# A change to a kernel

A Trainium2 kernel in Tile. Each change is traced through the code before it is run; then its result is given, and at the end why.

## The inputs

From the reference program:

~~~python
kernel_name = 'mk_flamingo_gated_d2_seqx_r8_f2ac7b'
~~~

The reference program's inputs, by name, type and shape:

~~~text
x: float32 [64, 128, 128]
ctx_1024: float32 [64, 77, 128]
g_xattn: float32 [2]
g_ffn: float32 [2]
L0_xattn_fm_w: float32 [8, 8]
L0_xattn_fm_b: float32 [8]
L0_xattn_fc_w: float32 [128, 256]
L0_xattn_fc_b: float32 [128]
L0_ffn_router_w: float32 [8, 128]
L0_ffn_actor_w1: float32 [50, 128]
L0_ffn_actor_b1: float32 [50]
L0_ffn_actor_w2: float32 [6, 50]
L0_ffn_actor_b2: float32 [6]
L0_ffn_gate_w: float32 [8, 336, 128]
L0_ffn_up_w: float32 [8, 336, 128]
L0_ffn_down_w: float32 [8, 128, 336]
L1_xattn_Wq: float32 [128, 128]
L1_xattn_bq: float32 [128]
L1_xattn_Wk: float32 [128, 128]
L1_xattn_bk: float32 [128]
L1_xattn_Wv: float32 [128, 128]
L1_xattn_bv: float32 [128]
L1_xattn_Wo: float32 [128, 128]
L1_xattn_bo: float32 [128]
L1_xattn_rel_key_table: float32 [257, 8]
L1_xattn_rel_value_table: float32 [257, 8]
L1_ffn_Wg: float32 [128, 8]
L1_ffn_W1: float32 [8, 128, 256]
L1_ffn_W2: float32 [8, 256, 128]
~~~

## The kernel

This version passes the check below. Parts that the changes do not touch are left out, as marked.

~~~python
import itertools
import math
from contextlib import ExitStack
import concourse.bass as bass
import concourse.tile as tile
from concourse import mybir
from concourse.masks import make_identity
from concourse._compat import with_exitstack
F32 = mybir.dt.float32
F32R = mybir.dt.float32r
BF16 = mybir.dt.bfloat16
AF = mybir.ActivationFunctionType
ALU = mybir.AluOpType
AX = mybir.AxisListType
PSUM = bass.MemoryType.PSUM
DRAM = bass.MemoryType.DRAM
B, S, D = 64, 128, 128
KL = 77
NH = 16
HD = 8
E = 8
INTER = 336
NEG = 2688 // 128
H1 = 256
AH = 50
NU = 2
UT = NU * S
UK = NU * KL
GT = 2 * UT
EPS = 1e-5
GC = math.sqrt(0.044715)
NLEFT = (INTER - 256) * E // 128
ELEFT = 3
def weave(tc, streams):
# ... lines 35 to 37 left out
    while todo:
        t = min(todo, key=lambda x: (x[0], x[1]))
        try:
            if t[4]:
                with tc.high_priority(offset=t[4]):
                    next(t[2])
            else:
                next(t[2])
            t[0] += t[3]
# ... lines 47 to 49 left out
PLAN = dict(
    out=(0, 0.2, 2000),
    wei=(0, 0.7, 0),
    max=(0.2, 0.95, 1000),
    fea=(0.2, 0.6, 1000),
    out1=(0.08, 0.32, 600),
    att1=(0, 0.45, 0),
    rel1=(0.55, 0.95, 0),
    relT=(0.6, 0.9, 500),
    relL=(0.5, 0.8, 500),
    prj1=(0.2, 0.55, 0),
    t0=(0, 1.1, 0),
    t1=(0, 1.15, 0),
    attE=(0, 0.35, 500),
    tE=(0.1, 1.1, 0),
    prjT=(0, 0.55, 1000),
    attL=(0.1, 0.4, 500),
    prjL=(0.2, 0.3, 500),
    rt0=(0.1, 1, 500),
    rt1=(0.3, 0.4, 1000),
)
class Spare:
    def __init__(self, pool, bufs):
        self.pool, self.bufs = pool, bufs
    def tile(self, shape, dt, tag, name):
        return self.pool.tile(shape, dt, tag="gu", bufs=self.bufs, name=name)
class Net:
    def __init__(self, ctx, tc, ins, out):
        self.ctx, self.tc, self.nc = ctx, tc, tc.nc
        self.i = ins
        self.out = out
    def layernorm(self, x, n, pool, w):
        nc = self.nc
        st = pool.tile([128, n, 6], F32, tag="ln_st" + w, bufs=2, name="ln_st")
        mv = pool.tile([128, n, 2], F32, tag="ln_mv" + w, bufs=2, name="ln_mv")
        for b in range(n):
            nc.vector.bn_stats(st[:, b, :], x[:, b, :])
        for b in range(n):
            nc.vector.bn_aggr(mv[:, b, :], st[:, b, :])
        rs = pool.tile([128, n], F32, tag="ln_rs" + w, bufs=2, name="ln_rs")
        nc.gpsimd.tensor_scalar(rs, mv[:, :, 1], EPS, None, ALU.add)
        nc.gpsimd.tensor_tensor(rs, rs, self.mhalf[:, :n], ALU.pow)
        xn = pool.tile([128, n, 128], F32, tag="ln_xn" + w, bufs=1, name="ln_xn")
        for b in range(n):
            self.ln_last = nc.vector.tensor_scalar(xn[:, b, :], x[:, b, :], mv[:, b, 0:1], rs[:, b : b + 1],
                                                   ALU.subtract, ALU.mult)
        return xn
    def split3(self, f, out3):
        nc = self.nc
        nc.vector.tensor_copy(out3[:, 0], f)
        nc.gpsimd.tensor_tensor(f, f, out3[:, 0], ALU.subtract)
        nc.vector.tensor_copy(out3[:, 1], f)
        nc.gpsimd.tensor_tensor(out3[:, 2], f, out3[:, 1], ALU.subtract)
    def stack_out(self, dq, dk, f3, nq):
        nc = self.nc
        for n, c, p in ((0, 3, 0), (3, 2, 1), (5, 1, 2)):
            nc.sync.dma_start(out=dq[n : n + c].rearrange("i p t -> p i t"),
                              in_=f3[:, p, :nq].unsqueeze(1).to_broadcast([128, c, nq]))
            nc.sync.dma_start(out=dk[n : n + c].rearrange("i p t -> p i t"), in_=f3[:, :c, nq:])
    def stack_q(self, dq, f3, nq):
        for n, c, p in ((0, 3, 0), (3, 2, 1), (5, 1, 2)):
            self.nc.sync.dma_start(out=dq[n : n + c].rearrange("i p t -> p i t"),
                                   in_=f3[:, p, :nq].unsqueeze(1).to_broadcast([128, c, nq]))
    def stack_k(self, dk, f3, nk):
        for n, c in ((0, 3), (3, 2), (5, 1)):
            self.nc.sync.dma_start(out=dk[n : n + c].rearrange("i p t -> p i t"), in_=f3[:, :c, :nk])
    def hilo(self, hi, lo, src):
        nc = self.nc
        nc.scalar.copy(hi, src)
        nc.vector.tensor_tensor(lo, src, hi.bitcast(F32), ALU.subtract)
    def mm3(self, ps, wh, wl, xh, xl, start=True, stop=True):
        nc = self.nc
        nc.tensor.matmul(ps, lhsT=wh, rhs=xh, start=start, stop=False)
        nc.tensor.matmul(ps, lhsT=wh, rhs=xl, start=False, stop=False)
        nc.tensor.matmul(ps, lhsT=wl, rhs=xh, start=False, stop=stop)
    def load_split(self, pool, stage, src, shape, name):
        nc = self.nc
        hi = pool.tile(shape, F32R, name=name + "_h", tag=name + "_h")
        lo = pool.tile(shape, F32R, name=name + "_l", tag=name + "_l")
        cols = shape[1]
        step = 512
        for c in range(0, cols, step):
            n = min(step, cols - c)
            st = stage.tile([128, step], F32, tag="t", bufs=3, name="wst")
            nc.sync.dma_start(out=st[:, :n], in_=src[:, c : c + n])
# ... lines 135 to 137 left out
    def bcast_row(self, pool, src, n, name):
        t = pool.tile([128, n], F32, name=name, tag=name)
        self.nc.sync.dma_start(out=t, in_=src.partition_broadcast(128))
        return t
    def setup(self):
        nc, tc, ctx = self.nc, self.tc, self.ctx
        c = self.cp = ctx.enter_context(tc.tile_pool(name="const", bufs=1))
        self.pending = None
        self.dp = ctx.enter_context(tc.tile_pool(name="dram", bufs=2, space=DRAM))
        self.ident = c.tile([128, 128], F32, name="ident", tag="ident")
        make_identity(nc, self.ident)
        self.identb = c.tile([128, 128], BF16, name="identb", tag="identb")
        nc.vector.tensor_copy(self.identb, self.ident)
        self.sel = c.tile([24, 8], BF16, name="sel", tag="sel")
        self.sel16 = c.tile([24, 8, 16], BF16, name="sel16", tag="sel16")
        self.sel32 = c.tile([24, 8], F32, name="sel32", tag="sel32")
        nc.vector.tensor_tensor(self.sel32, self.ident[:24, 0:8], self.ident[:24, 8:16], ALU.add)
        nc.vector.tensor_tensor(self.sel32, self.sel32, self.ident[:24, 16:24], ALU.add)
        nc.vector.tensor_copy(self.sel, self.sel32)
        nc.vector.tensor_copy(self.sel16, self.sel32.unsqueeze(2).to_broadcast([24, 8, 16]))
        self.mhalf = c.tile([128, 4], F32, name="mhalf", tag="mhalf")
        nc.gpsimd.memset(self.mhalf, -0.5)
        g = c.tile([128, 4], F32, name="gates", tag="gates")
        nc.sync.dma_start(out=g[:, 0:2], in_=self.i["g_xattn"].partition_broadcast(128))
        nc.sync.dma_start(out=g[:, 2:4], in_=self.i["g_ffn"].partition_broadcast(128))
        self.tg = c.tile([128, 4], F32, name="tgates", tag="tgates")
        nc.scalar.activation(self.tg, g, AF.Tanh)
        self.x2d = self.dp.tile([B // 4, 128, 4, 128], F32, name="x2d", tag="x2d", bufs=1)
        self.tri = c.tile([128, 8, 8], F32, name="tri", tag="tri")
# ... lines 167 to 169 left out
        self.after = c.tile([128, 8], F32, name="after", tag="after")
        for e in range(E):
            nc.gpsimd.memset(self.after[:, e : e + 1], float(E - 1 - e))
    def softmax_rank(self, pool, lg, n):
        nc = self.nc
        mx = pool.tile([128, n], F32, tag="r_mx", bufs=2, name="r_mx")
        nc.vector.tensor_reduce(mx, lg, AX.X, ALU.max)
        p = pool.tile([128, n, 8], F32, tag="r_p", bufs=2, name="r_p")
        nc.vector.tensor_tensor(p, lg, mx.unsqueeze(2).to_broadcast([128, n, 8]), ALU.subtract)
        nc.scalar.activation(p, p, AF.Exp)
        sm = pool.tile([128, n], F32, tag="r_sm", bufs=2, name="r_sm")
# ... lines 181 to 183 left out
        ge = pool.tile([128, n, 8, 8], F32, tag="r_ge", bufs=1, name="r_ge")
# ... lines 185 to 187 left out
        rk = pool.tile([128, n, 8], F32, tag="r_rk", bufs=2, name="r_rk")
        r2 = pool.tile([128, n, 8], F32, tag="r_r2", bufs=2, name="r_r2")
# ... lines 190 to 194 left out
    def l0_setup(self, c, w):
        nc, i = self.nc, self.i
        self.fmW = w.tile([128, 128], F32, name="fmW", tag="fmW")
        nc.sync.dma_start(out=self.fmW, in_=i["fm_blk"])
        self.fmb = w.tile([128, 2], F32, name="fmb", tag="fmb")
        nc.sync.dma_start(out=self.fmb[:, 0:1], in_=i["fm_b_rep"])
        nc.scalar.mul(self.fmb[:, 1:2], self.fmb[:, 0:1], -1.0)
        self.fcw = c.tile([128, 2, 128], F32, name="fcw", tag="fcw")
# ... lines 203 to 205 left out
        self.kst = []
        self.va = []
        for n in range(3):
            t = w.tile([99, NH, UK], BF16, name=f"kst{n}", tag=f"kst{n}")
            self.kst.append(t)
            v = w.tile([KL, NU, NH, 17], F32, name=f"va{n}", tag=f"va{n}")
            self.va.append(v)
    def l0_ffn_setup(self, w):
# ... lines 214 to 219 left out
        self.ab1 = w.tile([AH, 1], F32, name="ab1", tag="ab1")
        nc.sync.dma_start(out=self.ab1, in_=i["actor_b1"].unsqueeze(1))
        self.ab1c = w.tile([AH, 1], F32, name="ab1c", tag="ab1c")
        nc.scalar.mul(self.ab1c, self.ab1, GC)
        self.aw2 = w.tile([AH, 32], F32, name="aw2", tag="aw2")
        nc.sync.dma_start(out=self.aw2, in_=i["actor_w2T"])
        self.ab2 = self.bcast_row(w, i["actor_b2"], 6, "ab2")
        self.idx6 = w.tile([128, 6], F32, name="idx6", tag="idx6")
        for j in range(6):
            nc.gpsimd.memset(self.idx6[:, j : j + 1], float(j - 8))
    def l0_features(self, u, st):
# ... lines 231 to 233 left out
        kst, va = self.kst[u % 3], self.va[u % 3]
        xg = self.f0.tile([128, NU, 128], F32, tag="xg", bufs=4, name="xg")
        nc.sync.dma_start(out=xg, in_=i["x"][b0 : b0 + NU].rearrange("b p d -> p b d"))
        cg = a.tile([KL, NU, 128], F32, tag="cg", bufs=2, name="cg")
        nc.sync.dma_start(out=cg, in_=i["ctx_1024"][b0 : b0 + NU].rearrange("b p d -> p b d"))
        xn = self.layernorm(xg, NU, a, "a")
        nc.gpsimd.tensor_tensor(xg, xg, self.fcb.unsqueeze(1).to_broadcast([128, NU, 128]), ALU.add)
        NT = UT + UK
        pt = pm.tile([128, 512], F32, tag="misc", name="pt")
# ... lines 243 to 246 left out
        xT = a.tile([128, NT], F32, tag="xT", bufs=1, name="xT")
        nc.scalar.copy(xT, pt[:, :NT])
        yield
        pz = pm.tile([128, 512], F32, tag="misc", name="pz")
        nc.tensor.matmul(pz[:, :NT], lhsT=self.fmW, rhs=xT, start=True, stop=True)
        f = a.tile([128, 2 * NT], F32, tag="feat", bufs=1, name="feat")
# ... lines 253 to 261 left out
        for b in range(NU):
            pv = pm.tile([128, 512], F32, tag="misc", name="pv")
# ... lines 264 to 268 left out
        f3 = a.tile([128, 3, 2 * NT], BF16, tag="f3", bufs=1, name="f3")
# ... lines 270 to 272 left out
        dq = dp.tile([6, 128, 2 * UT], BF16, tag="dq", name="dq")
        dk = dp.tile([6, 128, 2 * UK], BF16, tag="dk", name="dk")
        self.stack_out(dq, dk, f3, 2 * UT)
        qst = a.tile([99, NH, UT], BF16, tag="qst", bufs=3, name="qst")
# ... lines 277 to 282 left out
    def l0_maxima(self, s):
        nc, a, pm, dp = self.nc, self.ap, self.pmisc, self.dp
        ps_s, qst, kst = self.pS, s["qst"], s["kst"]
        m = a.tile([128, NH, NU], F32, tag="mx", bufs=2, name="mx")
        banks = itertools.cycle(s["spare"][:2] + [ps_s])
        for b in range(NU):
            for h0, h1 in ((0, 6), (6, 11), (11, 16)):
                sp = next(banks).tile([128, 512], F32, tag="S", name="S")
# ... lines 291 to 297 left out
        pn = pm.tile([128, 512], F32, tag="misc", name="pn")
        NB = NH * NU
        nc.tensor.transpose(pn[:NB, :128], m.rearrange("p h b -> p (h b)"), self.ident)
        n3 = a.tile([NB, 3, 128], BF16, tag="n3", bufs=1, name="n3")
        nr = a.tile([NB, 128], F32, tag="nr", bufs=1, name="nr")
# ... lines 303 to 308 left out
    def l0_weighted(self, s):
        nc, a = self.nc, self.ap
        ps_t, qst, kst, va = self.pST, s["qst"], s["kst"], s["va"]
        av = a.tile([128, 4, NU, 128], F32, tag="av", bufs=1, name="av")
        vp = self.avp
        banks = itertools.cycle([ps_t] + s["spare"][2:])
        def weigh(b, hg, p):
            for j in range(4):
                nc.tensor.matmul(vp[32 * j : 32 * j + 17, hg, :], lhsT=va[:, b, 4 * j + hg, :],
                                 rhs=p[:, j, :], start=True, stop=True, tile_position=(0, 32 * j))
            if hg == 3:
                nc.scalar.copy(av[:, :, b, :], vp)
        last = None
        for b in range(NU):
            for hg in range(4):
                st = next(banks).tile([128, 4, 128], F32, tag="ST", name="ST")
                for j in range(4):
                    h = 4 * j + hg
                    nc.tensor.matmul(st[:KL, j, :], lhsT=kst[:, h, b * KL : (b + 1) * KL],
                                     rhs=qst[:, h, b * S : (b + 1) * S], start=True, stop=True)
                p = a.tile([KL, 4, 128], F32, tag="P", bufs=3, name="P")
                nc.scalar.activation(p, st[:KL], AF.Exp, scale=1.0 / math.sqrt(128.0))
                if last:
                    weigh(*last)
                last = (b, hg, p)
                yield
        weigh(*last)
        yield
        T = NU * S
        od = self.dp.tile([4, 32, 4, T], F32, tag="od16", name="od")
        nc.sync.dma_start(out=od.rearrange("j r g t -> (j r) g t"), in_=av.rearrange("p g b q -> p g (b q)"))
        s["o"] = self.normalize(od, 16, NU)
    def l0_project(self, u, s, x1s):
        nc, pm = self.nc, self.pmisc
        o, xg = s["o"], s["xg"]
        if u % 2 == 0:
            self.x1n = self.fp.tile([128, 4, 128], F32, tag="x1", bufs=3, name="x1")
        x1 = self.x1n[:, (u % 2) * NU : (u % 2) * NU + NU, :]
        pf = pm.tile([128, 512], F32, tag="misc", name="pf")
        for b in range(NU):
            for c in range(2):
                nc.tensor.matmul(pf[:, b * 128 : (b + 1) * 128], lhsT=o[:, c, b * S : (b + 1) * S],
                                 rhs=self.fcw[:, c, :], start=(c == 0), stop=(c == 1))
        nc.vector.scalar_tensor_tensor(x1, pf[:, : NU * 128].rearrange("p (b d) -> p b d", b=NU), self.tg[:, 0:1], xg,
                                       ALU.mult, ALU.add)
        if u % 2:
            x1s[u // 2] = self.x1n
        yield
    def normalize(self, od, nd, n, extra=None):
        nc, a, dp = self.nc, self.ap, self.dp
        nch = nd * NH // 128
        T = n * S
        den = a.tile([NH * n, 128], F32, tag="den", bufs=1, name="den")
        nc.sync.dma_start(out=den, in_=od[:, nd].rearrange("j g (b q) -> j (g b) q", b=n))
        o = self.fp.tile([128, nch, T], F32, tag="o", bufs=2, name="o")
        ny = 4 // nch
        for y in range(ny):
            nc.sync.dma_start(out=o[y::ny], in_=od[:, :nd, y * nch : (y + 1) * nch].rearrange("j d c t -> d j (c t)"))
        nc.vector.reciprocal(den, den)
        dr = dp.tile([nd, NH * n, 128], F32, tag=f"dr{nd}_{n}", name="dr")
        nc.sync.dma_start(out=dr.rearrange("d p q -> p d q"),
                          in_=den.unsqueeze(1).to_broadcast([NH * n, nd, 128]))
        rr = a.tile([128, nch, T], F32, tag="rr", bufs=1, name="rr")
        nc.sync.dma_start(out=rr, in_=dr.rearrange("d (x c b) q -> (d x) c (b q)", c=nch, b=n))
        if extra is not None:
            nc.gpsimd.tensor_tensor(o, o, extra, ALU.add)
        nc.gpsimd.tensor_tensor(o, o, rr, ALU.mult)
        return o
    def l0_route(self, s):
        x1 = s["x"]
        nc, i, a, pm = self.nc, self.i, self.fp, self.pmisc
        xn = self.layernorm(x1, 4, a, "f")
        yield
        pt = self.pGU.tile([128, 512], F32, tag="gu", bufs=self.gub, name="ptf")
        for b in range(4):
            nc.tensor.transpose(pt[:, b * 128 : (b + 1) * 128], xn[:, b, :], self.ident)
        xh = a.tile([128, GT], F32R, tag="xh", bufs=2, name="xh")
        xl = a.tile([128, GT], F32R, tag="xl", bufs=2, name="xl")
# ... lines 387 to 389 left out
        pr = self.pGU.tile([128, 512], F32, tag="gu", bufs=self.gub, name="pr")
        self.mm3(pr[:72], self.rt[0], self.rt[1], xh, xl)
        lgT = a.tile([72, GT], F32, tag="lgT", bufs=1, name="lgT")
# ... lines 393 to 395 left out
        ww = self.f0.tile([AH, GT], F32, tag="ww", bufs=1, name="act_w")
        nc.scalar.activation(ww, pr[:AH], AF.Square, bias=self.ab1c, scale=GC)
        nc.vector.scalar_tensor_tensor(ww, ww, 1.0, uu, ALU.add, ALU.mult)
        nc.scalar.activation(ww, ww, AF.Tanh, scale=math.sqrt(2.0 / math.pi))
        nc.vector.scalar_tensor_tensor(ww, ww, 1.0, uu, ALU.add, ALU.mult)
        yield
        pl = self.pmisc.tile([128, 512], F32, tag="misc", name="pl")
# ... lines 403 to 406 left out
        aT = a.tile([128, 128], F32, tag="aT", bufs=1, name="aT")
        nc.scalar.copy(aT, pl[:, 128:256])
        nc.tensor.transpose(pl[:, 256:384], aT, self.ident)
        lg = a.tile([128, 4, 16], F32, tag="lg", bufs=2, name="lg")
        nc.vector.tensor_copy(lg[:, :, 0:8], pl[:, :64].rearrange("p (b c) -> p b c", c=16)[:, :, 0:8])
        nc.vector.scalar_tensor_tensor(lg[:, :, 8:14], pl[:, 256:384].rearrange("p (b c) -> p b c", c=32)[:, :, 0:6], 0.5,
                                       self.ab2.unsqueeze(1).to_broadcast([128, 4, 6]), ALU.mult, ALU.add)
        yield
        p, rk = self.softmax_rank(a, lg[:, :, 0:8], 4)
        al = a.tile([128, 4, 6], F32, tag="al", bufs=2, name="al")
        nc.vector.tensor_scalar(al, lg[:, :, 8:14], -30.0, 30.0, ALU.max, ALU.min)
        am = a.tile([128, 4], F32, tag="am", bufs=2, name="am")
        nc.vector.tensor_reduce(am, al, AX.X, ALU.max)
        nc.vector.tensor_tensor(al, al, am.unsqueeze(2).to_broadcast([128, 4, 6]), ALU.is_equal)
        nc.vector.tensor_tensor(al, al, self.idx6.unsqueeze(1).to_broadcast([128, 4, 6]), ALU.mult)
        nc.vector.tensor_reduce(am, al, AX.X, ALU.min)
        nc.vector.tensor_scalar(am, am, 8.0, None, ALU.add)
        nc.vector.tensor_tensor(rk, rk, am.unsqueeze(2).to_broadcast([128, 4, 8]), ALU.is_le)
        nc.vector.tensor_tensor(p, p, rk, ALU.mult)
# ... lines 426 to 429 left out
    def l0_ffn(self, g, s):
        nc, a = self.nc, self.fp
        x1, xh, xl, sd = s["x"], s["xh"], s["xl"], s["sd"]
        acc = a.tile([128, GT], F32, tag="acc", bufs=2, name="acc")
        def hidden(m, scale=None):
            pg = self.pGU.tile([128, 512], F32, tag="gu", bufs=self.gub, name="pg")
            self.mm3(pg, self.wg[0][:, m * 128 : (m + 1) * 128], self.wg[1][:, m * 128 : (m + 1) * 128], xh, xl)
            pu = self.pGU.tile([128, 512], F32, tag="gu", bufs=self.gub, name="pu")
            self.mm3(pu, self.wu[0][:, m * 128 : (m + 1) * 128], self.wu[1][:, m * 128 : (m + 1) * 128], xh, xl)
            t = a.tile([128, GT], F32, tag="t", bufs=3, name="t")
# ... lines 440 to 444 left out
            hh = a.tile([128, GT], F32R, tag="hh", bufs=3, name="hh")
            hl = a.tile([128, GT], F32R, tag="hl", bufs=3, name="hl")
# ... lines 447 to 449 left out
        def down(py, hs, start, stop):
            for n, (m, hh, hl) in enumerate(hs):
                self.mm3(py, self.wd[0][:, m * 128 : (m + 1) * 128], self.wd[1][:, m * 128 : (m + 1) * 128], hh, hl,
                         start=start and n == 0, stop=stop and n == len(hs) - 1)
        def down_expert(e, hs):
            sb = self.score_in(sd, e)
            py = self.pY.tile([128, 512], F32, tag="y", name="py")
            down(py, hs, True, True)
            self.add_expert(e, acc, py, sb)
        late = None
        for e in range(E):
            hs = []
            for c in range(2):
                if e == ELEFT + 1 and c == 0:
                    hs.append(h)
                    continue
                hs.append(hidden(2 * e + c))
                yield
                if late:
                    down_expert(*late)
                    late = None
                    yield
                if e == 1 and c == 1:
                    self.flush()
            late = (e, hs)
            if e == ELEFT:
                sl = self.f0.tile([128, GT], F32, tag="sl", name="sl")
                nc.scalar.copy(sl, self.spread(self.sel16.rearrange("k e r -> k (e r)"), sd))
                last = None
                for n in range(NLEFT):
                    h = hidden(2 * E + n, sl)
                    yield
                    if late:
                        down_expert(*late)
                        late = None
                        py = self.pY.tile([128, 512], F32, tag="y", name="py")
                    else:
                        down(py, [last], n == 1, False)
                    last = h
# ... lines 489 to 491 left out
                down(py, [last], False, True)
                nc.vector.tensor_tensor(acc, acc, py, ALU.add)
                yield
        if late:
# ... lines 496 to 498 left out
    def flush(self):
        if self.pending:
            acc, x, out = self.pending
            nc = self.nc
            po = self.pY.tile([128, 512], F32, tag="y", name="po")
            for b in range(4):
                nc.tensor.transpose(po[:, b * 128 : (b + 1) * 128], acc[:, b * 128 : (b + 1) * 128], self.ident)
            nc.vector.tensor_tensor(x, x, po.rearrange("p (b d) -> p b d", b=4), ALU.add)
            nc.sync.dma_start(out=out, in_=x)
            self.pending = None
    def scores_out(self, p):
        nc, a = self.nc, self.fp
        p3 = a.tile([128, 3, 4, E], BF16, tag="p3", bufs=2, name="p3")
        self.split3(p, p3)
        pp = self.pmisc.tile([128, 1024], BF16, tag="misc", name="pp")
        p3b = a.tile([128, 4, 3, E], BF16, tag="p3b", bufs=2, name="p3b")
        nc.vector.tensor_copy(p3b, p3.rearrange("q i b e -> q b i e"))
        for b in range(4):
            nc.tensor.transpose(pp[:24, b * 128 : (b + 1) * 128], p3b[:, b].rearrange("q i e -> q (i e)"), self.identb)
        s3 = a.tile([24, GT], BF16, tag="s3", bufs=2, name="s3")
        nc.scalar.copy(s3, pp[:24, :GT])
        return s3
    def spread(self, w, s3):
        pb = self.pmisc.tile([128, 512], F32, tag="misc", name="pb")
        self.nc.tensor.matmul(pb, lhsT=w, rhs=s3, start=True, stop=True)
        return pb
    def score_in(self, s3, e):
        sb = self.fp.tile([128, GT], F32, tag="sb", bufs=2, name="sb")
        self.nc.scalar.copy(sb, self.spread(self.sel[:, e : e + 1].to_broadcast([24, 128]), s3))
        return sb
    def add_expert(self, e, acc, py, sb):
        nc = self.nc
        if e == 0:
            nc.vector.tensor_tensor(acc, sb, py, ALU.mult)
        else:
            ys = self.fp.tile([128, GT], F32, tag="ys", bufs=2, name="ys")
            nc.vector.tensor_tensor(ys, sb, py, ALU.mult)
            (nc.vector if e % 2 else nc.gpsimd).tensor_tensor(acc, acc, ys, ALU.add)
    def sbank(self):
        while True:
            pool, tag = next(self.banks)
            if pool is not self.pST:
                return pool.tile([128, 512], F32, tag=tag, name="S")
    def bank(self):
        pool, tag = next(self.banks)
        return pool.tile([128, 512], F32, tag=tag, name="S")
    def l1_setup(self, w):
        nc, tc, i = self.nc, self.tc, self.i
        self.wqkv = w.tile([128, 3, 128], F32, name="wqkv", tag="wqkv")
        nc.sync.dma_start(out=self.wqkv, in_=i["wqkv"].rearrange("p (c o) -> p c o", c=3))
        self.bqkv = w.tile([128, 3], F32, name="bqkv", tag="bqkv")
        nc.sync.dma_start(out=self.bqkv, in_=i["bqkv"])
        self.wo = w.tile([128, 128], F32, name="wo", tag="wo")
        nc.sync.dma_start(out=self.wo, in_=i["wo"])
        self.bo = self.bcast_row(w, i["bo"], 128, "bo")
        nc.vector.tensor_scalar(self.bo, self.bo, self.tg[:, 1:2], None, ALU.mult)
        stage = self.fp
        self.rt1 = self.load_split(w, stage, i["wg"], [128, 8], "rt1")
        tk = stage.tile([HD, 204], F32, name="tk", tag="t", bufs=3)
        nc.sync.dma_start(out=tk, in_=i["relk"])
        tk3 = stage.tile([HD, 3, 204], BF16, name="tk3", tag="t", bufs=3)
        self.split3(tk, tk3)
        dt = self.dp.tile([6, HD, 204], BF16, tag="dt", name="dt", bufs=1)
        for n, p in enumerate((0, 1, 2, 0, 1, 0)):
            nc.sync.dma_start(out=dt[n], in_=tk3[:, p])
        self.tst = w.tile([112, 204], BF16, name="tst", tag="tst")
        for r in range(2):
            nc.sync.dma_start(out=self.tst[64 * r : 64 * r + 48], in_=dt.rearrange("i d j -> (i d) j"))
        self.rv = w.tile([KL, 131, HD], F32, name="rv", tag="rv")
        rv = i["relv"]
        nc.sync.dma_start(out=self.rv.rearrange("p n d -> p (n d)"),
                          in_=bass.AP(tensor=rv.tensor, offset=rv.offset, ap=[[HD, KL], [1, 131 * HD]]))
    def l1_buffers(self, nb):
        nc, a = self.nc, self.pp
        self.va1 = []
        for n in range(2):
            v = a.tile([KL, nb, NH, HD + 1], F32, name=f"vb{n}", tag=f"vb{n}")
            nc.gpsimd.memset(v[:, :, :, HD : HD + 1], 1.0)
            self.va1.append(v)
        self.nva = 0
    def l1_ffn_setup(self, w):
        i, stage = self.i, self.fp
        self.w1s = self.load_split(w, stage, i["w1_T"], [128, 16 * 128], "w1s")
        self.w2s = self.load_split(w, stage, i["w2_P"], [128, 16 * 128], "w2s")
    def l1_project(self, g, b0, nb, st):
# ... lines 584 to 586 left out
        NT, NK = nb * S, nb * KL
        xg = a.tile([128, nb, 128], F32, tag="xg1", bufs=1, name="xg")
        nc.sync.dma_start(out=xg, in_=self.x2d[g, :, b0 : b0 + nb, :])
        cg = a.tile([KL, nb, 128], F32, tag="cg", bufs=1, name="cg")
        nc.sync.dma_start(out=cg, in_=i["ctx_1024"][4 * g + b0 : 4 * g + b0 + nb].rearrange("b p d -> p b d"))
        xn = self.layernorm(xg, nb, a, "a")
        pc = pm.tile([128, 512], F32, tag="misc", name="pc")
        for b in range(nb):
            nc.tensor.transpose(pc[:, b * KL : (b + 1) * KL], cg[:, b, :], self.ident[:KL, :KL])
        cT = a.tile([128, NK], F32, tag="cT", bufs=1, name="cT")
        nc.scalar.copy(cT, pc[:, :NK])
        px = pm.tile([128, 512], F32, tag="misc", name="px")
        for b in range(nb):
            nc.tensor.transpose(px[:, b * S : (b + 1) * S], xn[:, b, :], self.ident)
        xT = a.tile([128, NT], F32, tag="xT", bufs=1, name="xT")
        nc.scalar.copy(xT, px[:, :NT])
        yield
        def proj(n, src, w, tag):
            pz = pm.tile([128, 512], F32, tag="misc", name="pz")
            nc.tensor.matmul(pz[:, :w], lhsT=self.wqkv[:, n, :], rhs=src, start=True, stop=True)
            f = a.tile([128, NT], F32, tag=tag, bufs=1, name="f" + "qkv"[n])
            nc.scalar.activation(f[:, :w], pz[:, :w], AF.Identity, bias=self.bqkv[:, n : n + 1])
            return f[:, :w]
        f = proj(1, cT, NK, "feat")
        yield
        f3 = a.tile([128, 3, NT], BF16, tag="f3", bufs=1, name="f3")
        self.split3(f, f3[:, :, :NK])
        dk = dp.tile([6, 128, NK], BF16, tag=f"dk{nb}", name="dk1")
        self.stack_k(dk, f3, NK)
        nr = nb // 2
        kst = a.tile([64 * nr - 16, NH, 2, KL], BF16, tag="kst", bufs=1, name="kst")
        for r in range(nr):
            nc.sync.dma_start(out=kst[64 * r : 64 * r + 48],
                              in_=dk.rearrange("i (d h) (r b t) -> r (i d) h b t", h=NH, r=nr, t=KL)[r])
        yield
        f = proj(0, xT, NT, "feat")
        yield
        f3 = a.tile([128, 3, NT], BF16, tag="f3", bufs=1, name="f3")
        self.split3(f, f3[:, :, :NT])
        dq = dp.tile([6, 128, NT], BF16, tag=f"dq{nb}", name="dq1")
        self.stack_q(dq, f3, NT)
        qst = a.tile([64 * nr - 16, NH, 2, S], BF16, tag="qst", bufs=1, name="qst")
        for r in range(nr):
            nc.sync.dma_start(out=qst[64 * r : 64 * r + 48],
                              in_=dq.rearrange("i (d h) (r b t) -> r (i d) h b t", h=NH, r=nr, t=S)[r])
        yield
        vT = proj(2, cT, NK, "xT")
        yield
        pv = pm.tile([128, 512], F32, tag="misc", name="pv")
        for b in range(nb):
            nc.tensor.transpose(pv[:KL, b * 128 : (b + 1) * 128], vT[:, b * KL : (b + 1) * KL], self.ident)
        for b in range(nb):
            nc.vector.tensor_copy(va[:, b, :, 0:HD],
                                  pv[:KL, b * 128 : (b + 1) * 128].rearrange("p (d h) -> p h d", h=NH))
        st[g, b0, nb] = dict(qst=qst, kst=kst, va=va)
        yield
    def l1_relate(self, u, st):
        yield from self.l1_rel(st[u], u[2])
    def l1_rel(self, s, nb):
        nc, a, dp = self.nc, self.rp, self.dp
        qst = s["qst"]
        C, nr, nq = 2 * NH, nb // 2, 32
        rd = dp.tile([nr, 4, C, nq, KL], F32, tag=f"ra{nb}", name="ra")
        copies = itertools.cycle((nc.scalar.copy, nc.vector.tensor_copy))
        queues = itertools.cycle((nc.scalar, nc.sync))
        c0 = 0
        for n1 in (6, 6, 5, 5, 5, 5):
            banks = [self.bank() for r in range(nr)]
            for n in range(n1):
                for x in range(4):
                    q = nq * x + c0 + n
                    for r in range(nr):
                        nc.tensor.matmul(banks[r][32 * x : 32 * x + 32, n * KL : (n + 1) * KL],
                                         lhsT=qst[64 * r : 64 * r + 48, :, :, q],
                                         rhs=self.tst[64 * r : 64 * r + 48, 127 - q : 204 - q], start=True, stop=True,
                                         tile_position=(64 * r, 32 * x))
            for r in range(nr):
                sg = a.tile([128, 6, KL], F32, tag="sg", bufs=4, name="sg")
                next(copies)(sg[:, :n1, :], banks[r][:, : n1 * KL].rearrange("p (n k) -> p n k", k=KL))
                next(queues).dma_start(out=rd[r, :, :, c0 : c0 + n1, :].rearrange("x c n k -> (x c) n k"),
                                       in_=sg[:, :n1])
                yield
            c0 += n1
        s["rq"] = rd
        yield
    def l1_attend(self, s, nb):
        nc, a, dp = self.nc, self.ap, self.dp
        qst, kst, va = s["qst"], s["kst"], s["va"]
        C = NH * nb
        nq = 512 // C
        rel = self.rel
        rqs = {}
        def fetch(r):
            rq = self.rp.tile([128, 2 * NH, KL], F32, tag="rq", bufs=self.rqb, name="rq")
            for x in range(4):
                nc.sync.dma_start(out=rq[32 * x : 32 * x + 32], in_=s["rq"][r, x].rearrange("c n k -> n c k"))
            rqs[r] = rq.rearrange("q (j g b) k -> q g b j k", j=4, b=2)
        od = dp.tile([4, 32, 4, nb, S], F32, tag=f"od{HD}_{nb}", name="od")
        relg = rel.rearrange("k q (j g) b e -> k g b j q e", j=4)
        def scores(b, hg):
            m = a.tile([128, 4], F32, tag="mx", bufs=3, name="mx")
            sc = a.tile([128, 4, KL], F32, tag="sc", bufs=2, name="sc")
            r = slice(64 * (b // 2), 64 * (b // 2) + 48)
            sp = self.sbank().rearrange("p (j k) -> p j k", j=4)
            for j in range(4):
                h = 4 * j + hg
                nc.tensor.matmul(sp[:, j, :KL], lhsT=qst[r, h, b % 2, :], rhs=kst[r, h, b % 2, :], start=True, stop=True,
                                 tile_position=(r.start, 0))
            nc.vector.tensor_tensor(sc, sp[:, :, :KL], rqs[b // 2][:, hg, b % 2], ALU.add)
            nc.vector.tensor_reduce(m, sc, AX.X, ALU.max)
            nc.gpsimd.tensor_tensor(sc, sc, m.unsqueeze(2).to_broadcast([128, 4, KL]), ALU.subtract)
            return sc
        def expo(b, hg, sc):
            st = self.pST.tile([128, 4, 128], F32, tag="ST", name="ST")
            for j in range(4):
                nc.tensor.transpose(st[:KL, j, :], sc[:, j, :], self.ident)
            nc.scalar.activation(relg[:, hg, b], st[:KL].rearrange("k j (q e) -> k j q e", e=2), AF.Exp,
                                 scale=1.0 / math.sqrt(HD))
        def weigh(b, hg):
            for j in range(4):
                nc.tensor.matmul(self.avp[32 * j : 32 * j + HD + 1, hg, :], lhsT=va[:, b, 4 * j + hg, :],
                                 rhs=relg[:, hg, b, j, :], start=True, stop=True, tile_position=(0, 32 * j))
            if hg == 3:
                av = a.tile([128, 4, S], F32, tag="av", bufs=2, name="av")
                nc.scalar.copy(av, self.avp)
                nc.scalar.dma_start(out=od[:, :, :, b].rearrange("j r g q -> (j r) g q"), in_=av)
        parts = [(b, hg) for b in range(nb) for hg in range(4)]
        sc = {}
        for r in range(nb // 2):
            fetch(r)
        for n in range(len(parts) + 2):
            if n < len(parts):
                sc[n] = scores(*parts[n])
            if 0 <= n - 1 < len(parts):
                expo(*parts[n - 1], sc.pop(n - 1))
            if n >= 2:
                weigh(*parts[n - 2])
            yield
        rvs = a.tile([128, C, 32], F32, tag="rvs", bufs=1, name="rvs")
# ... lines 726 to 736 left out
        rd = dp.tile([HD, C, 4, 32], F32, tag=f"rd{nb}", name="rd")
        for j in range(4):
            nc.sync.dma_start(out=rd[:, :, j, :], in_=rvs[32 * j : 32 * j + HD])
        rp = a.tile([128, 1, nb * S], F32, tag="rvs", bufs=1, name="rp")
        nc.sync.dma_start(out=rp[:, 0, :], in_=rd.rearrange("d (h b) j t -> (d h) (b j t)", h=NH))
        s["o"] = self.normalize(od.rearrange("j r g b q -> j r g (b q)"), HD, nb, rp)
    def l1_out(self, g, b0, nb, s):
        nc, pm = self.nc, self.pmisc
        o = s["o"]
        if b0 == 0:
            self.x3n = self.fp.tile([128, 4, 128], F32, tag="x1", bufs=3, name="x3")
        x3 = self.x3n[:, b0 : b0 + nb, :]
        nc.sync.dma_start(out=x3, in_=self.x2d[g, :, b0 : b0 + nb, :])
        nc.gpsimd.tensor_tensor(x3, x3, self.bo.unsqueeze(1).to_broadcast([128, nb, 128]), ALU.add)
        yield
        pf = pm.tile([128, 512], F32, tag="misc", name="pf")
# ... lines 753 to 755 left out
        nc.vector.scalar_tensor_tensor(x3, pf[:, : nb * 128].rearrange("p (b d) -> p b d", b=nb), self.tg[:, 1:2], x3,
                                       ALU.mult, ALU.add)
        if b0 + nb == 4:
            self.xs[self.ng + g] = self.x3n
        yield
    def l1_route(self, s):
        x3 = s["x"]
        nc, a = self.nc, self.fp
        xn = self.layernorm(x3, 4, a, "f")
        yield
        pt = self.pmisc.tile([128, 512], F32, tag="misc", name="ptf")
        for b in range(4):
            nc.tensor.transpose(pt[:, b * 128 : (b + 1) * 128], xn[:, b, :], self.ident)
        xh = a.tile([128, GT], F32R, tag="xh", bufs=2, name="xh")
        xl = a.tile([128, GT], F32R, tag="xl", bufs=2, name="xl")
# ... lines 771 to 773 left out
        pr = self.pmisc.tile([128, 512], F32, tag="misc", name="pr")
        self.mm3(pr[:8], self.rt1[0], self.rt1[1], xh, xl)
        lgT = a.tile([8, GT], F32, tag="lgT", bufs=1, name="lgT")
        nc.scalar.copy(lgT, pr[:8])
        pl = self.pmisc.tile([128, 512], F32, tag="misc", name="pl")
        for b in range(4):
            nc.tensor.transpose(pl[:, b * 8 : b * 8 + 8], lgT[:, b * 128 : (b + 1) * 128], self.ident[:8, :8])
        lg = a.tile([128, 4, 8], F32, tag="lg", bufs=2, name="lg")
# ... lines 782 to 786 left out
        sm = a.tile([128, 4], F32, tag="am", bufs=2, name="sm")
# ... lines 788 to 795 left out
    def l1_ffn(self, g, s):
        nc, a = self.nc, self.fp
        x3, xh, xl, sd = s["x"], s["xh"], s["xl"], s["sd"]
        acc = a.tile([128, GT], F32, tag="acc", bufs=2, name="acc")
        def down(e, hs):
            sb = self.score_in(sd, e)
            py = self.pY.tile([128, 512], F32, tag="y", name="py")
            for c, (m, hh, hl) in enumerate(hs):
                self.mm3(py, self.w2s[0][:, m], self.w2s[1][:, m], hh, hl, start=(c == 0), stop=(c == 1))
            self.add_expert(e, acc, py, sb)
        late = None
        for e in range(E):
            hs = []
            for c in range(2):
                m = slice((2 * e + c) * 128, (2 * e + c + 1) * 128)
                pz = self.pGU.tile([128, 512], F32, tag="gu", bufs=self.gub, name="pz1")
                self.mm3(pz, self.w1s[0][:, m], self.w1s[1][:, m], xh, xl)
                t = a.tile([128, GT], F32, tag="t", bufs=3, name="t")
                nc.scalar.activation(t, pz, AF.Relu)
                nc.vector.tensor_tensor(t, t, pz, ALU.mult)
                hh = a.tile([128, GT], F32R, tag="hh", bufs=3, name="hh")
                hl = a.tile([128, GT], F32R, tag="hl", bufs=3, name="hl")
# ... lines 818 to 831 left out
    def experts(self, ngroups):
        for n in range(2 * ngroups):
            if n == ngroups:
                self.flush()
                self.next_layer()
            while n not in self.routed:
                yield False
            for _ in (self.l0_ffn, self.l1_ffn)[n // ngroups](n % ngroups, self.routed.pop(n)):
                self.done += 1
                yield True
        self.flush()
    def route(self, n):
        s = dict(x=self.xs.pop(n))
        yield from (self.l0_route, self.l1_route)[n // self.ng](s)
        self.routed[n] = s
    def tape(self, n):
        for _ in range(n):
            r = next(self.work, None)
            if r is None:
                return
            yield
            if r is False:
                return
    def step(self, streams, rate, window, target=None, x1=None):
        if x1 is not None:
            while self.done < self.parts(x1 - 2) + 8 and next(self.work, None):
                pass
        n = rate if target is None else max(0, min(rate, int(target) - self.done))
        weave(self.tc, streams + [(self.tape(n), n, *window)])
    def parts(self, g):
        return PARTS0 * min(g, self.ng) + PARTS1 * max(g - self.ng, 0)
    def run(self, ngroups):
        tc, nc = self.tc, self.nc
# ... lines 865 to 869 left out
        self.fp = ctx.enter_context(tc.tile_pool(name="work", bufs=1))
        ps = {n: ctx.enter_context(tc.tile_pool(name="ps" + n, bufs=1, space=PSUM)) for n in ("m", "S", "T", "A", "y")}
        self.pmisc, self.pS, self.pST, self.pY = ps["m"], ps["S"], ps["T"], ps["y"]
        self.avp = ps["A"].tile([128, 4, 128], F32, tag="AV", name="AV")
# ... lines 874 to 883 left out
        for k in range(nun + 2):
# ... lines 885 to 891 left out
            if k < nun:
                w.append((self.l0_features(k, st), 5, *PLAN["fea"]))
            if k >= 4 and k % 2 == 0:
                w.append((self.route((k - 4) // 2), 6, *PLAN["rt0"]))
            self.step(w, 20, PLAN["t0"], math.ceil(PARTS0 / 2 * (k + 1 - 5.0)),
                      (k - 3) // 2 if k > 2 and k % 2 else None)
            if k == 1:
                with tc.issue_after(self.last_dma.ins):
                    self.l0_ffn_setup(f0)
        acm.__exit__(None, None, None)
        w1cm, w1 = self.pool("w1", side="right")
        self.l1_setup(w1)
        rpcm, self.rp = self.pool("rp", side="right")
        self.rqb = 1
        acm, self.ap = self.pool("a1h", side="right")
        self.pp = self.ap
        self.l1_buffers(2)
        self.rel = self.ap.tile([KL, S // 2, NH, 2, 2], F32, tag="rel", name="rel")
# ... lines 910 to 921 left out
        for k in range(1, ngroups + 3):
            w = []
            u = (k - 2, 0, 4) if k > 2 else h1 if k == 2 else h0
            if k - 2 < ngroups:
                w.append((self.l1_out(*u, s1.pop(u)), 2, *PLAN["out1"]))
            if k == 2:
                acm.__exit__(None, None, None)
                rpcm.__exit__(None, None, None)
                rpcm, self.rp = self.pool("rp4", side="right")
                self.rqb = 2
                acm, self.ap = self.pool("a1", side="right")
                self.rel = self.ap.tile([KL, S // 2, NH, 4, 2], F32, tag="rel", name="rel")
            if k == 1:
                w.append((self.l1_attend(s1[h1], 2), 13, *PLAN["attL"]))
            elif k - 1 < ngroups:
                w.append((self.l1_attend(s1[k - 1, 0, 4], 4), 23, *PLAN["att1" if k < ngroups else "attE"]))
            if k < ngroups:
                w.append((self.l1_project(k, 0, 4, s1), 8, *PLAN["prj1"]))
                w.append((self.l1_relate((k, 0, 4), s1), 13, *PLAN["rel1"]))
            if 0 <= k - 2 < ngroups:
                w.append((self.route(ngroups + k - 2), 6, *PLAN["rt1"]))
            self.step(w, 28, PLAN["t1" if k < ngroups else "tE"],
                      self.parts(ngroups) + PARTS1 * (k + 1 - 3.0), ngroups + k - 2 if k > 2 and k - 2 < ngroups else None)
        for _ in self.tape(1000):
            pass
# ... lines 947 to 949 left out
    def pool(self, name, **k):
        cm = self.tc.tile_pool(name=name, bufs=1, **k)
        return cm, cm.__enter__()
    def next_layer(self):
        tc = self.tc
        for cm in self.f0_open:
            cm.__exit__(None, None, None)
        self.f0_open = None
        s2 = self.ctx1.enter_context(tc.tile_pool(name="psS2", bufs=1, space=PSUM))
        self.pGU = self.ctx1.enter_context(tc.tile_pool(name="psg1", bufs=1, space=PSUM))
        self.gub = 2
        self.banks = itertools.cycle(((self.pS, "S"), (s2, "S2"), (self.pST, "ST")))
        self.l1_ffn_setup(self.ctx1.enter_context(tc.tile_pool(name="f1", bufs=1)))
        self.ppcm, self.pp = self.pool("p1")
        self.l1_buffers(4)
def o_rows(w, nd):
    nch = nd * NH // 128
    order = []
    for c in range(nch):
        for d in range(nd):
            for x in range(128 // nd):
                order.append((x * nch + c) * nd + d)
    return w[order]
def host_layout(a):
    import numpy as np
    a = {k: np.asarray(v) for k, v in a.items()}
    o = {k: a[k] for k in ("x", "ctx_1024", "g_xattn", "g_ffn")}
    blk = np.zeros((NH, HD, HD, NH), a["L0_xattn_fm_w"].dtype)
    for h in range(NH):
        blk[h, :, :, h] = a["L0_xattn_fm_w"].T
    o["fm_blk"] = blk.reshape(128, 128)
    o["fm_b_rep"] = np.repeat(a["L0_xattn_fm_b"], NH).reshape(128, 1)
    o["fc_wT"] = o_rows(a["L0_xattn_fc_w"].T, 16)
    o["fc_b"] = a["L0_xattn_fc_b"]
    def cols(w):
        wt = w.transpose(2, 0, 1)
        full = wt[:, :, :256].reshape(128, -1)
        left = wt[:, :, 256:].reshape(128, E, NLEFT, 16).transpose(0, 2, 1, 3).reshape(128, -1)
        return np.concatenate([full, left], axis=1)
# ... lines 989 to 1002 left out
    def dh(w):
        return w.reshape(w.shape[:-1] + (NH, HD)).swapaxes(-1, -2).reshape(w.shape)
# ... lines 1005 to 1015 left out
def kernel_body(ctx: ExitStack, tc: tile.TileContext, ins: dict, out: bass.AP):
    net = Net(ctx, tc, ins, out)
    net.setup()
    net.run(B // 4)
def kernel(**inputs):
# ... lines 1021 to 1025 left out
    for name, arr in host_layout(inputs).items():
        arrays[f"in_{name}_dram"] = arr
        ins[name] = nc.dram_tensor(f"in_{name}_dram", arr.shape, mybir.dt.from_np(arr.dtype), kind="ExternalInput").ap()
    out = nc.dram_tensor("out_0_dram", (B, S, D), F32, kind="ExternalOutput").ap()
# ... lines 1030 to 1034 left out
~~~

## The check

Each version is built for the chip and then run in the instruction-level simulator with its race detector on. The run must end, and the outputs must be finite and agree with the reference within bounds. A version can fail by a data race, a semaphore race, a deadlock, NaN or inf, wrong values, a read of memory that it has not written, or a refusal by the build. The simulator fills memory that was never written with NaN and refuses most reads of bytes that still belong to an earlier tile. Tile gives a tile its slot at its first write; tiles of one tag take their slots in the order in which the code first writes them, while other ready work may be reordered; a deadlock over slots is found when the kernel is built. The race detector takes semaphore waits and drains, with what follows from them, as order. Queue order serves between TensorE's matmuls and transposes, except in the row-tile case below; on another engine it does not order a compute instruction's write after an earlier compute instruction's read, whatever the distance. It also counts as data races, when nothing orders them, two engines on one PSUM bank and 32-partition quadrant, reads included; two matmuls from different row tiles of one tiling mode into one bank and quadrant; and two Pool instructions in which different Q7 cores both read or both write the same 16 partitions, the cores being counted from each operand's start partition. A wait on an engine's compute instruction covers its earlier compute instructions. Most reads of SBUF or PSUM bytes last written under another tensor's name are refused, padding included.

## Change 1, to the kernel above

~~~diff
--- before.py
+++ after.py
@@ -52,12 +52,12 @@
     wei=(0, 0.7, 0),
     max=(0.2, 0.95, 1000),
     fea=(0.2, 0.6, 1000),
-    out1=(0.08, 0.32, 600),
-    att1=(0, 0.45, 0),
-    rel1=(0.55, 0.95, 0),
+    out1=(0.25, 0.4, 600),
+    att1=(0, 0.85, 0),
+    rel1=(0.35, 0.95, 0),
     relT=(0.6, 0.9, 500),
     relL=(0.5, 0.8, 500),
-    prj1=(0.2, 0.55, 0),
+    prj1=(0, 0.35, 0),
     t0=(0, 1.1, 0),
     t1=(0, 1.15, 0),
     attE=(0, 0.35, 500),
@@ -66,7 +66,7 @@
     attL=(0.1, 0.4, 500),
     prjL=(0.2, 0.3, 500),
     rt0=(0.1, 1, 500),
-    rt1=(0.3, 0.4, 1000),
+    rt1=(0.45, 0.7, 1000),
 )
 class Spare:
     def __init__(self, pool, bufs):
@@ -78,7 +78,7 @@
         self.ctx, self.tc, self.nc = ctx, tc, tc.nc
         self.i = ins
         self.out = out
-    def layernorm(self, x, n, pool, w):
+    def layernorm(self, x, n, pool, w, place=None):
         nc = self.nc
         st = pool.tile([128, n, 6], F32, tag="ln_st" + w, bufs=2, name="ln_st")
         mv = pool.tile([128, n, 2], F32, tag="ln_mv" + w, bufs=2, name="ln_mv")
@@ -89,7 +89,9 @@
         rs = pool.tile([128, n], F32, tag="ln_rs" + w, bufs=2, name="ln_rs")
         nc.gpsimd.tensor_scalar(rs, mv[:, :, 1], EPS, None, ALU.add)
         nc.gpsimd.tensor_tensor(rs, rs, self.mhalf[:, :n], ALU.pow)
-        xn = pool.tile([128, n, 128], F32, tag="ln_xn" + w, bufs=1, name="ln_xn")
+        xn = place
+        if xn is None:
+            xn = pool.tile([128, n, 128], F32, tag="ln_xn" + w, bufs=1, name="ln_xn")
         for b in range(n):
             self.ln_last = nc.vector.tensor_scalar(xn[:, b, :], x[:, b, :], mv[:, b, 0:1], rs[:, b : b + 1],
                                                    ALU.subtract, ALU.mult)
@@ -589,7 +591,7 @@
         nc.sync.dma_start(out=xg, in_=self.x2d[g, :, b0 : b0 + nb, :])
         cg = a.tile([KL, nb, 128], F32, tag="cg", bufs=1, name="cg")
         nc.sync.dma_start(out=cg, in_=i["ctx_1024"][4 * g + b0 : 4 * g + b0 + nb].rearrange("b p d -> p b d"))
-        xn = self.layernorm(xg, nb, a, "a")
+        xn = self.layernorm(xg, nb, a, "a", xg)
         pc = pm.tile([128, 512], F32, tag="misc", name="pc")
         for b in range(nb):
             nc.tensor.transpose(pc[:, b * KL : (b + 1) * KL], cg[:, b, :], self.ident[:KL, :KL])
@@ -614,7 +616,7 @@
         dk = dp.tile([6, 128, NK], BF16, tag=f"dk{nb}", name="dk1")
         self.stack_k(dk, f3, NK)
         nr = nb // 2
-        kst = a.tile([64 * nr - 16, NH, 2, KL], BF16, tag="kst", bufs=1, name="kst")
+        kst = a.tile([64 * nr - 16, NH, 2, KL], BF16, tag="kst", bufs=nr, name="kst")
         for r in range(nr):
             nc.sync.dma_start(out=kst[64 * r : 64 * r + 48],
                               in_=dk.rearrange("i (d h) (r b t) -> r (i d) h b t", h=NH, r=nr, t=KL)[r])
@@ -625,7 +627,7 @@
         self.split3(f, f3[:, :, :NT])
         dq = dp.tile([6, 128, NT], BF16, tag=f"dq{nb}", name="dq1")
         self.stack_q(dq, f3, NT)
-        qst = a.tile([64 * nr - 16, NH, 2, S], BF16, tag="qst", bufs=1, name="qst")
+        qst = a.tile([64 * nr - 16, NH, 2, S], BF16, tag="qst", bufs=nr, name="qst")
         for r in range(nr):
             nc.sync.dma_start(out=qst[64 * r : 64 * r + 48],
                               in_=dq.rearrange("i (d h) (r b t) -> r (i d) h b t", h=NH, r=nr, t=S)[r])
@@ -667,20 +669,23 @@
                                        in_=sg[:, :n1])
                 yield
             c0 += n1
-        s["rq"] = rd
-        yield
+        s["rd"], s["rqs"] = rd, {}
+        for b in range(min(nb, self.early)):
+            self.l1_fetch(s, b)
+        yield
+    def l1_fetch(self, s, b):
+        rq = self.rp.tile([128, NH, KL], F32, tag="rq", bufs=self.rqb, name="rq")
+        for x in range(4):
+            self.nc.sync.dma_start(out=rq[32 * x : 32 * x + 32],
+                                   in_=s["rd"][b // 2, x].rearrange("(h e) n k -> e n h k", e=2)[b % 2])
+        s["rqs"][b] = rq.rearrange("q (j g) k -> q g j k", j=4)
     def l1_attend(self, s, nb):
         nc, a, dp = self.nc, self.ap, self.dp
         qst, kst, va = s["qst"], s["kst"], s["va"]
         C = NH * nb
         nq = 512 // C
         rel = self.rel
-        rqs = {}
-        def fetch(r):
-            rq = self.rp.tile([128, 2 * NH, KL], F32, tag="rq", bufs=self.rqb, name="rq")
-            for x in range(4):
-                nc.sync.dma_start(out=rq[32 * x : 32 * x + 32], in_=s["rq"][r, x].rearrange("c n k -> n c k"))
-            rqs[r] = rq.rearrange("q (j g b) k -> q g b j k", j=4, b=2)
+        rqs = s["rqs"]
         od = dp.tile([4, 32, 4, nb, S], F32, tag=f"od{HD}_{nb}", name="od")
         relg = rel.rearrange("k q (j g) b e -> k g b j q e", j=4)
         def scores(b, hg):
@@ -692,7 +697,7 @@
                 h = 4 * j + hg
                 nc.tensor.matmul(sp[:, j, :KL], lhsT=qst[r, h, b % 2, :], rhs=kst[r, h, b % 2, :], start=True, stop=True,
                                  tile_position=(r.start, 0))
-            nc.vector.tensor_tensor(sc, sp[:, :, :KL], rqs[b // 2][:, hg, b % 2], ALU.add)
+            nc.vector.tensor_tensor(sc, sp[:, :, :KL], rqs[b][:, hg], ALU.add)
             nc.vector.tensor_reduce(m, sc, AX.X, ALU.max)
             nc.gpsimd.tensor_tensor(sc, sc, m.unsqueeze(2).to_broadcast([128, 4, KL]), ALU.subtract)
             return sc
@@ -712,9 +717,12 @@
                 nc.scalar.dma_start(out=od[:, :, :, b].rearrange("j r g q -> (j r) g q"), in_=av)
         parts = [(b, hg) for b in range(nb) for hg in range(4)]
         sc = {}
-        for r in range(nb // 2):
-            fetch(r)
+        ahead = self.rqb - 1
+        for b in range(len(rqs), min(nb, ahead)):
+            self.l1_fetch(s, b)
         for n in range(len(parts) + 2):
+            if n % 4 == 0 and ahead <= n // 4 + ahead < nb:
+                self.l1_fetch(s, n // 4 + ahead)
             if n < len(parts):
                 sc[n] = scores(*parts[n])
             if 0 <= n - 1 < len(parts):
@@ -902,7 +910,7 @@
         w1cm, w1 = self.pool("w1", side="right")
         self.l1_setup(w1)
         rpcm, self.rp = self.pool("rp", side="right")
-        self.rqb = 1
+        self.rqb, self.early = 2, 0
         acm, self.ap = self.pool("a1h", side="right")
         self.pp = self.ap
         self.l1_buffers(2)
@@ -928,7 +936,7 @@
                 acm.__exit__(None, None, None)
                 rpcm.__exit__(None, None, None)
                 rpcm, self.rp = self.pool("rp4", side="right")
-                self.rqb = 2
+                self.rqb, self.early = 3, 2
                 acm, self.ap = self.pool("a1", side="right")
                 self.rel = self.ap.tile([KL, S // 2, NH, 4, 2], F32, tag="rel", name="rel")
             if k == 1:
~~~

### Trace

1. The diff, in order.
 - PLAN moves the windows of `out1`, `att1`, `rel1`, `prj1` and `rt1`, which changes emission order only.
 - `layernorm` gains `place`; `l1_project` passes `xg`, so tag `ln_xna` disappears from its pool.
 - `kst` and `qst` take `bufs=nr`: 1 for nb=2, 2 for nb=4.
 - `l1_rel` stores `s["rd"]` and `s["rqs"]`, and fetches `min(nb, self.early)` blocks.
 - `l1_fetch` makes rq tiles `[128, 16, 77]` in place of `[128, 32, 77]`.
 - `l1_attend` reads `rqs[b][:, hg]` and fetches ahead.
 - `rqb, early` become 2, 0 in pool rp, and 3, 2 in pool rp4.

2. Does the in-place layernorm lose data? `bn_stats` reads `x[:, b, :]`, and `bn_aggr` feeds `mv`. The final `tensor_scalar` reads and writes `xg[:, b, :]` elementwise at the same address and dtype. The xn transposes follow as tracked readers. The printed `l1_project` does not use raw `xg` later, and `l1_out` reloads x from `self.x2d`. Values stay right.

3. Does the new index pick the same data? In `l1_rel` the lhsT is `qst[.., :, :, q]`, with free dims (h, 2), so the output row is c = 2h + e. The old view was `"q (j g b) k"` with b innermost. The new `"(h e) n k -> e n h k"` at `[b % 2]` takes c = 2h + b%2, giving `[32, 16, 77]`, which matches `rq[32 * x : 32 * x + 32]`. Then h = 4j + g and `rqs[b][:, hg]` is `[128, 4, 77]`, the shape of `sp[:, :, :KL]`. Only the DRAM side is rearranged, and its last dim stays contiguous. Closed.

4. Fetch trips for nb=2: rqb=2, ahead=1. The prefetch makes b=0, n=0 fetches 1, and n=4 gives 2 < 2, false. Both blocks exist before use.
 For nb=4 with early=2: rqs holds 0 and 1, so the prefetch range is empty. n=0 fetches 2, n=4 fetches 3, and n=8 gives 4 < 4, false. Block 3 takes the slot of block 0, whose last reader is `scores` at n=3, already emitted. The next group's block 0 takes block 1's slot, whose last reader is n=7.

5. Can the next group's early fetches interleave wrongly? `l1_relate` for group k runs 0.35 to 0.95, with its fetches in the last trip. `l1_attend` for k-1 runs 0 to 0.85, so its n=4 fetch and its readers come first. Group 1 is related at k=1 under early=0, so no tile of the closed rp pool is carried into k=2. There rqs is empty, and 0 and 1 are fetched from rp4. No slot cycle is visible. The body of `weave` is partly hidden.

6. Does relate start before `st[u]` exists? `prj1` is (0, 0.35) with 8 steps. The seventh `next` reaches `st[g, b0, nb] = dict(...)`, before 0.35, and relate begins at 0.35. `out1` ends at 0.4 and `rt1` begins at 0.45, so `xs` is filled. Attend for k-1 now overlaps project for k: two slots of `qst` and `kst` hold k-1 and k, and `va1` has two buffers. DRAM tags `ra4`, `dk4` and `dq4` keep `bufs=2`. Order is sound.

7. Space. Doubling costs kst 16·2·77·2 = 4928 and qst 16·2·128·2 = 8192 bytes per partition, together 13120. Savings are ln_xn 2048 and rq 2·9856 − 3·4928 = 4928. Net growth is 6144 bytes in the nb=4 phase. Live then: const, work, w1, f1, p1, rp4, a1.

8. The work pool, in bytes (32-byte rounding): x1 6144, o 4096, xh and xl 8192, lgT 2048, aT 512, lg 512, al and am 256, the r_ tags 1920, acc 4096, t 6144, hh 6144, hl 6144, sb 4096, ys 4096, p3 and p3b 768, s3 2048, ln tags 2368. Sum 59584.
 const, printed tiles: 512+256+32+256+32+32+32+32+256+32 = 1472. fcw and fcb (1536) may be there too; fcb's line is hidden, so both stay outside this sum.
 w1: wqkv 1536, bqkv 32, wo 512, bo 512, rt1 64, tst 416, rv 4192 = 7264.
 f1: four tiles of 2048 F32R columns, 4·8192 = 32768.

9. p1 after the change: va1 4608, xg1 2048, cg 2048, cT 1232, xT 2048, feat 2048, f3 3072, kst 9856, qst 16384, ln small tags 320 = 43664. The line naming the pool in `l1_project` is hidden; whichever live pool it is, the bytes coexist with the rest.
 rp4: sg 4·1856 = 7424 and rq 14784 = 22208.
 a1: mx 96, sc 2496, rel 64·16·4·2·4 = 32768, av 4096, rvs 64·32·4 = 8192, den 512, rr 2048 = 50208.

10. Total: 59584+1472+7264+32768+43664+22208+50208 = 217168. The Trainium skill's SBUF page gives 224 KiB active less 16 KiB of DMA-descriptor scratch, about 208 KiB = 212992. The new version exceeds it by 4176 bytes, before fcw and fcb. The same sum for the version before is 211024, or 212560 with fcw and fcb, just inside.

11. Are these pools really live together? `next_layer` opens f1 and p1 and must have run before the nb=4 buffers serve. At k=2 the code opens rp4 and a1, while `if k < ngroups` still runs `l1_project(k, 0, 4, s1)`, which needs p1. f1 holds `w1s` for `l1_ffn` until the end. work and w1 hold `x1` and `wqkv`. They are all live at k=2.

12. Could the limit differ? The constructor lines of `kernel` are hidden. If they shrink the descriptor scratch, 217168 could fit under the 229376 active bytes. Those lines cannot be guessed. The half phase, by printed tiles with f0 open (six split weights of 2688 columns, 64512 bytes), also comes near 212992, which suits a kernel packed to that limit.

13. Weighing. Indices, slot reuse, the in-place write and the stream order all close. The fault with numbers behind it is SBUF space at `self.pool("a1", side="right")` beside the grown p1: about 4 to 6 KiB too much. It would be met while building, before any simulation. The doubt is the hidden scratch setting. Should space suffice, the riskiest new access is the early `l1_fetch` reusing rq slots, closed by the tracked readers in `scores`. The forecast is a build refusal for space.

Verdict before the run: the build refuses it (chance of passing: 39 in 100).

### Result

The version was refused by the build.

~~~text
ValueError: Not enough space for pool "a1" with 49.03125 kb per partition, max_allocated=0 in MemoryType.SB. There was 44.78125 kb per partition left
  Pool allocated at kernel.py:960
  line 1039, in kernel: kernel_body(tc, ins, out)
~~~

## Trying a fix

Steps 7 to 11 found it: pool "a1" needs 49.03125 kb, step 9's 50208 bytes, and 44.78125 kb are left, so 4352 bytes are missing. One rq buffer of 4928 bytes covers that; `kst` and `qst` keep their doubling, which the moved windows need.

~~~diff
--- before.py
+++ after.py
@@ -937,5 +937,5 @@
                 rpcm.__exit__(None, None, None)
                 rpcm, self.rp = self.pool("rp4", side="right")
-                self.rqb, self.early = 3, 2
+                self.rqb, self.early = 2, 1
                 acm, self.ap = self.pool("a1", side="right")
                 self.rel = self.ap.tile([KL, S // 2, NH, 4, 2], F32, tag="rel", name="rel")
~~~

rp4 shrinks by 4928 bytes, leaving 50784 for the 50208 of a1: 576 spare. With `ahead` 1, block 0 comes from `l1_rel` (or the prefetch at k=2), and n=0, 4, 8 fetch 1, 2, 3, without repeats. Each reused slot's readers are already emitted, also for the next group's block 0. `early` must fall with `rqb`, or n=0 would fetch block 1 twice. The remaining risk is a fault hidden behind the refusal, in the moved streams. Chance of passing: 77 in 100.

The patched version passed the check.

The run confirms that one rq slot fewer lets a1 fit and that the check meets no second fault in the patched version; the patched version was not run on a chip. The patch cures the fault, since the bytes are freed. It gives up part of the change: the third rq slot and the second early block. The bytes could also come from `sg` with two buffers and `av` with one, 5760 bytes, which no run tested. Nor did a run test that the moved windows need the doubling of `kst` and `qst`, and the order of emission that the try relies on rests in part on lines of `weave` that are left out.

## Why change 1 failed

The rule that decides the case is that pools live together must fit the partition; it comes from the message. a1 itself did not grow: of its live neighbours, the pool that holds `kst` and `qst` grew by 11072 bytes, while rp4 shrank by 4928. Before the change, single `kst` and `qst` buffers protected these lines: net growth of 6144 against 4352 missing means that the version before had 1792 bytes to spare.

On a chip. The build refuses this version, so no program exists and nothing reaches a chip.

The trace in hindsight. The forecast was right, and steps 7 to 11 decided it. Step 9 has one slip: "cT 1232" under 32-byte rounding is 1248, so p1 is 43680. Step 10's "217168" then becomes 217184 and "4176" becomes 4192, somewhat below the shortage that the build reported. Its "212560 with fcw and fcb" for the version before leaves 432 bytes, where the message implies 1792. The result settles step 12's doubt: whatever the hidden constructor lines set, the version does not fit. Steps 9 and 12 leaned on hidden lines, and step 12's half-phase sum was never written out.

The data paths of steps 2 to 6 were first simulated in the patched version, which passed. Step 4's count for nb=4 is with three rq slots and two early blocks; the patched version has two slots and one early block.

To carry over. When a change adds or enlarges tiles or buffers in a nearly full SBUF, add up in bytes, at the opening of each pool, every pool then live, crediting the tags removed; the pool refused can be one that the change did not enlarge.
